# A change to a kernel

A Trainium2 kernel in raw Bass. Each change is traced through the code before it is run; then its result is given, and at the end why.

## The inputs

From the reference program:

~~~python
kernel_name = 'mk_adj_preln_d4_adj_r2_1ae990'
~~~

The reference program's inputs, by name, type and shape:

~~~text
x: float32 [1354, 256]
adj: int32 [1354, 1354]
L0_gnn_W: float32 [256, 256]
L1_gnn_W1: float32 [8, 256, 64]
L1_gnn_a1: float32 [8, 128]
L1_gnn_Wo: float32 [512, 256]
L1_gnn_ao: float32 [512]
L1_gnn_lin1_w: float32 [256, 512]
L1_gnn_lin1_b: float32 [512]
L1_gnn_lin2_w: float32 [512, 256]
L1_gnn_lin2_b: float32 [256]
L2_gnn_in_W: float32 [256, 256]
L2_gnn_in_b: float32 [256]
L2_gnn_out_W: float32 [256, 256]
L2_gnn_out_b: float32 [256]
L2_gnn_r_W: float32 [256, 768]
L2_gnn_r_b: float32 [256]
L2_gnn_z_W: float32 [256, 768]
L2_gnn_z_b: float32 [256]
L2_gnn_h_W: float32 [256, 768]
L2_gnn_h_b: float32 [256]
L2_gnn_o1_W: float32 [256, 256]
L2_gnn_o1_b: float32 [256]
L2_gnn_o2_W: float32 [256, 256]
L2_gnn_o2_b: float32 [256]
L3_gnn_W: float32 [256, 256]
L3_gnn_a: float32 [64]
L3_gnn_gamma: float32 [256]
L3_gnn_beta: float32 [256]
~~~

## The kernel

This version passes the check below. Parts that the changes do not touch are left out, as marked.

~~~python
import concourse.bass as bass
from concourse import mybir
from contextlib import ExitStack
F32 = mybir.dt.float32
F32R = mybir.dt.float32r
F16 = mybir.dt.float16
I32 = mybir.dt.int32
ALU = mybir.AluOpType
ACT = mybir.ActivationFunctionType
AX = mybir.AxisListType
RMAX = bass.bass_isa.ReduceOp.max
N, D = 1354, 256
NT = (N + 127) // 128
# ... lines 14 to 19 stand in the diff
        self.nc, self.ctx, self.tag, self.sems = nc, ctx, tag, []
    def sb(self, name, shape, dt):
        return self.ctx.enter_context(self.nc.sbuf_tensor(f"{self.tag}_{name}", shape, dt))
    def ps(self, name, shape, dt):
        return self.ctx.enter_context(self.nc.psum_tensor(f"{self.tag}_{name}", shape, dt))
    def sem(self, name):
        self.sems.append(self.nc.alloc_semaphore(f"{self.tag}_{name}"))
        return self.sems[-1]
    def block(self):
        self.ctx.callback(self.clear)
        return self.ctx.enter_context(self.nc.Block())
    def clear(self):
        self.nc.clear_and_free_semaphores(self.sems)
        self.nc.all_engine_barrier()
class Chain:
    def __init__(self, eng, sem):
        self.eng, self.sem, self.n = eng, sem, 0
    def done(self, ins):
        self.n += 1
        ins.then_inc(self.sem, 1)
    def wait(self):
        self.eng.wait_ge(self.sem, self.n)
    def step(self, ins):
        self.done(ins)
        self.wait()
def load_graph(nc, g, x_dram, adj_dram):
    with ExitStack() as ctx:
        s = Scope(nc, ctx, "load")
        NS = 3
        stage = s.sb("stage", [128, NS, N], I32)
        tp8 = [s.ps(f"tp8_{i}", [128, 8, 128], F16) for i in range(2)]
        tp3 = [s.ps(f"tp3_{i}", [128, NT - 8, 128], F16) for i in range(2)]
        arrived = [s.sem(f"arrived{i}") for i in range(NS)]
        x_in, cleared, ident_ok, even_ok, odd_ok, pad_ok = (
            s.sem(k) for k in ("x_in", "cleared", "ident_ok", "even_ok", "odd_ok", "pad_ok"))
        few = s.sb("few", [128, 3], F32)
        deg = [s.ps(f"deg{i}", [128, 512], F32) for i in range(3)]
        one16 = s.sb("one16", [128, 128], F16)
        turned, out8, out3, deg_mm, v = (s.sem(k) for k in ("turned", "out8", "out3", "deg_mm", "v"))
        block = s.block()
        def rows(t):
            return 128 if t < NT - 1 else TAIL
        @block.sync
        def _(sp):
            for t in range(NT):
                if t >= NS:
                    u = t - NS
                    sp.wait_ge(even_ok if u % 2 == 0 else odd_ok, u // 2 + 1)
                sp.dma_start(stage[0:rows(t), t % NS, :],
                             adj_dram[t * 128:t * 128 + rows(t), :]).then_inc(arrived[t % NS], 16)
        @block.gpsimd
        def _(pool):
            fills = [(g.A[:, :, N:NP], 0.0), (g.A[64:128, NT - 1, 0:N], 0.0), (g.x[64:128, NT - 1, :], 0.0),
                     (g.ident[:, :], 0.0), (g.ident16[:, :], 0.0), (g.ones[:, :], 1.0), (one16[:, :], 1.0)]
            for n, (region, value) in enumerate(fills):
                pool.memset(region, value).then_inc(cleared, 1)
                pool.wait_ge(cleared, n + 1)
            for m in (g.ident, g.ident16):
                pool.affine_select(out=m[:, :], in_=m[:, :], compare_op=ALU.not_equal, fill=1.0, base=0,
                                   pattern=[[-1, 128]], channel_multiplier=1).then_inc(ident_ok, 1)
            pool.wait_ge(ident_ok, 2)
            pool.tensor_copy(g.A[:, NT - 1, N:NP], g.ident16[:, TAIL:128]).then_inc(pad_ok, 1)
        def convert(eng, copy, t, ok):
            if t == NT - 1:
                eng.wait_ge(cleared, 7)
            eng.wait_ge(arrived[t % NS], 16 * (t // NS + 1))
            copy(g.A[0:rows(t), t, 0:N], stage[0:rows(t), t % NS, :]).then_inc(ok, 1)
        @block.scalar
        def _(act):
            act.dma_start(g.x[:, 0:NT - 1, :],
                          x_dram[0:(NT - 1) * 128, :].rearrange("(t p) f -> p t f", p=128)).then_inc(x_in, 16)
            act.wait_ge(cleared, 3)
            act.dma_start(g.x[0:TAIL, NT - 1, :], x_dram[(NT - 1) * 128:N, :]).then_inc(x_in, 16)
            for r in range(NT):
                if r % 2 == 1:
                    convert(act, lambda o, i: act.activation(o, i, ACT.Copy), r, odd_ok)
                if r >= 1:
                    act.wait_ge(turned, r)
                    act.activation(g.AT[:, 8:NT, (r - 1) * 128:r * 128], tp3[(r - 1) % 2][:, :, :],
                                   ACT.Copy).then_inc(out3, 1)
# ... lines 100 to 104 left out
        def _(dve):
# ... lines 106 to 114 left out
            for c, (a, w) in enumerate(CHV):
# ... lines 116 to 120 left out
        def _(pe):
# ... lines 122 to 135 left out
            for c, (a, w) in enumerate(CHV):
# ... lines 137 to 149 left out
def layernorm_relu(nc, g, tag, loads=()):
    with ExitStack() as ctx:
# ... lines 152 to 157 left out
        tp = [s.ps(f"tp{i}", [128, 2, 256], F32) for i in range(3)]
# ... lines 159 to 164 left out
        def _(dve):
# ... lines 166 to 177 left out
            for n, (a, k) in enumerate(pairs):
# ... lines 179 to 189 left out
        def _(pe):
            for n, (a, k) in enumerate(pairs):
# ... lines 192 to 199 left out
def cosine_attention(nc, g, wT):
    with ExitStack() as outer:
# ... lines 202 to 204 left out
        with ExitStack() as ctx:
# ... lines 206 to 209 left out
            bank = [s.ps(f"bank{i}", [128, 512], F32) for i in range(4)]
# ... lines 211 to 252 left out
def cosine_long(nc, g, wh, nsq):
    with ExitStack() as ctx:
# ... lines 255 to 258 left out
        diag = s.sb("diag", [128, NT, 128], F16)
        pt = [s.sb(f"pt{c}", [128, NT, CH[c][1]], F32) for c in range(3)]
        rsum = s.sb("rsum", [128, NT], F32)
        cosb = [s.ps(f"cosb{i}", [128, 512], F32) for i in range(4)]
        ag = [s.ps(f"ag{i}", [128, 512], F32) for i in range(4)]
# ... lines 264 to 274 left out
        def _(pe):
# ... lines 276 to 284 left out
            def cosines(c):
                a, w = CH[c]
                for t in range(NT):
# ... lines 288 to 290 left out
                    for q, (p, r) in enumerate(((0, 0), (0, 1), (1, 0))):
# ... lines 292 to 295 left out
            def add_up(c):
                for r in range(CH[c][0] // 128, (CH[c][0] + CH[c][1]) // 128):
                    if r >= 4:
                        pe.wait_ge(agg_out, r - 3)
                    off = r * 128 - CH[c][0]
                    for t in range(NT):
                        pe.wait_ge(pt_ok, NT * c + t + 1)
                        mm = pe.matmul(ag[r % 4][:, 0:D + 1], pt[c][:, t, off:off + 128], wh[:, t, :],
# ... lines 304 to 312 left out
        def _(act):
# ... lines 314 to 318 left out
            for c in range(3):
                w = CH[c][1]
# ... lines 321 to 325 left out
        def _(dve):
# ... lines 327 to 354 left out
            for c, (a, w) in enumerate(CH):
                for t in range(NT):
# ... lines 357 to 364 left out
                    for n, (lo, hi, m) in enumerate(pieces):
# ... lines 366 to 373 left out
def cosine_short(nc, g, wT, wh):
    with ExitStack() as ctx:
# ... lines 376 to 380 left out
        diag = s.sb("diag", [128, NT, 128], F16)
# ... lines 382 to 386 left out
        bank = [s.ps(f"bank{i}", [128, 512], F32) for i in range(8)]
# ... lines 388 to 397 left out
        def _(pe):
            for n, (m, c) in enumerate(blocks):
                a, w = CH[c]
# ... lines 401 to 416 left out
            for c, (a, w) in enumerate(CH):
# ... lines 418 to 423 left out
            for t in range(NT):
                for c, (a, w) in enumerate(CH):
# ... lines 426 to 442 left out
        def _(act):
            for n, (m, c) in enumerate(blocks):
                a, w = CH[c]
# ... lines 446 to 453 left out
            for c, (a, w) in enumerate(CH):
# ... lines 455 to 465 left out
        def _(dve):
# ... lines 467 to 482 left out
            for t in range(NT):
# ... lines 484 to 489 left out
                for c, (a, w) in enumerate(CH):
# ... lines 491 to 503 left out
def gat(nc, g, tag, inT, KT, space, H, O, val):
    w = space[:, 0:KT * H * O].rearrange("p (k o) -> p k o", o=H * O)
    ab = space[:, KT * H * O:(KT + 2) * H * O].rearrange("p (k o) -> p k o", o=H * O)
    with ExitStack() as ctx:
# ... lines 508 to 514 left out
        b.row = [s.sb(f"row{p}", [H, NP], F32R) for p in range(2)]
# ... lines 516 to 527 left out
def gat_prelude(nc, g, tag, inT, KT, w, ab, H, O, b):
    HO, V1 = H * O, O + 1
    val, wa = b.val, b.wa
    with ExitStack() as ctx:
# ... lines 532 to 546 left out
        sb_ = [s.ps(f"sb{i}", [128, 512], F32) for i in range(3)]
        ag = [s.ps(f"ag{i}", [128, 512], F32) for i in range(5)]
# ... lines 549 to 555 left out
        def _(pe):
# ... lines 557 to 566 left out
            for c, (a, wd) in enumerate(CH):
                for k in range(KT):
                    mm = pe.matmul(sb_[c][0:2 * H, 0:wd], wa[:, k, :], inT[:, k, a:a + wd],
# ... lines 570 to 584 left out
        def _(act):
# ... lines 586 to 599 left out
            for c, (a, wd) in enumerate(CH):
                ps = sb_[c][0:H, 0:wd]
                act.activation(ps, ps, ACT.Relu, bias=dcol[:, 0:1]).then_inc(relu_ok, 1)
                act.wait_ge(relu_ok, c + 1)
                act.activation(rowf[:, a:a + wd], ps, ACT.Exp, scale=-0.8).then_inc(exp_ok, 1)
            act.wait_ge(exp_ok, 3)
            act.activation(b.row[0][:, :], rowf[:, :], ACT.Copy).then_inc(hi_ok, 1)
# ... lines 607 to 610 left out
        def _(dve):
            c_ = Chain(dve, v)
            def peak(t):
                dve.wait_ge(val_ok, t + 1)
                for n, op in enumerate((ALU.max, ALU.min)):
                    dve.tensor_reduce(peaks[:, n, t:t + 1], vals[:, t, :, 0:O], axis=AX.XY, op=op).then_inc(peak_ok, 1)
            for n in range(2):
                for k in range(KT):
                    q = (n * KT + k) % 2
                    if n * KT + k >= 2:
                        dve.wait_ge(wa_ok, n * KT + k - 1)
                    c_.step(dve.tensor_tensor(prod[:, q, :], w[:, k, :], ab[:, n, :], ALU.mult))
                    dve.tensor_reduce(wa[:, k, n * H:(n + 1) * H], prod[:, q, :].rearrange("p (h o) -> p h o", h=H),
                                      axis=AX.X, op=ALU.add).then_inc(wa_ok, 1)
            if H > 1:
                vals = val[:, :, :].rearrange("p t (h o) -> p t h o", o=V1)
                c_.done(dve.memset(vals[:, :, :, O], 1.0))
                for t in range(early - 1):
                    peak(t)
            for c, (a, wd) in enumerate(CHV):
                dve.wait_ge(sd_mm, c + 1)
                ps = sb_[c][0:2 * H, 0:wd]
                c_.done(dve.tensor_reduce(tops[:, 0, c:c + 1], ps, axis=AX.X, op=ALU.max))
                c_.done(dve.tensor_reduce(tops[:, 1, c:c + 1], ps, axis=AX.X, op=ALU.min))
            c_.wait()
            c_.done(dve.tensor_reduce(top[:, 0:1], tops[:, 0, :], axis=AX.X, op=ALU.max))
            c_.step(dve.tensor_reduce(top[:, 1:2], tops[:, 1, :], axis=AX.X, op=ALU.min))
            c_.step(dve.tensor_tensor(top[:, 1:2], top[:, 0:1], top[:, 1:2], ALU.subtract))
            c_.step(dve.tensor_scalar(dtop[:, 0, :], g.ident[0:2 * H, 0:2 * H], top[:, 0:1], None, ALU.mult))
            dve.tensor_scalar(dtop[:, 1, :], g.ident[0:2 * H, 0:2 * H], top[:, 1:2], None,
                              ALU.mult).then_inc(top_ok, 1)
            dve.wait_ge(topb_mm, 1)
            dve.wait_ge(dn_mm, 1)
            c_.step(dve.tensor_copy(topb[:, :], ag[1][:, 0:4 * H]))
            c_.step(dve.tensor_copy(b.sd[:, :, :], ag[0][:, 0:NT * 2 * H].rearrange("p (t h) -> p t h", h=2 * H)))
            tb = topb[:, H:2 * H].unsqueeze(1).broadcast_to([128, NT, H])
            if H > 1:
                c_.step(dve.tensor_tensor(sn[:, :, :], b.sd[:, :, 0:H], tb, ALU.add))
                dve.tensor_scalar(sn[:, :, :], sn[:, :, :], 0.0, None, ALU.max).then_inc(dn_ok, 1)
            dve.tensor_tensor(dn[:, :, :], b.sd[:, :, H:2 * H], tb, ALU.subtract).then_inc(dn_ok, 1)
            c_.step(dve.tensor_tensor(dt[:, :], topb[0:H, H:2 * H], g.ident[0:H, 0:H], ALU.mult))
            dve.tensor_reduce(dcol[:, :], dt[:, :], axis=AX.X, op=ALU.add).then_inc(dcol_ok, 1)
            if H == 1:
                dve.wait_ge(f_ok, 2)
                for t in range(NT):
                    dve.wait_ge(wh_mm, t + 1)
                    c_.done(dve.tensor_copy(val[:, t, O:V1], b.f[:, t, 0, :]))
                    dve.tensor_tensor(val[:, t, 0:O], ag[2 + t % 3][:, 0:O], b.f[:, t, 0, :].broadcast_to([128, O]),
                                      ALU.mult).then_inc(val_ok, 1)
            else:
                for t in range(early - 1, NT):
                    peak(t)
                dve.wait_ge(peak_ok, 2 * NT)
                c_.done(dve.tensor_reduce(absmax[:, 0:1], peaks[:, 0, :], axis=AX.X, op=ALU.max))
                c_.step(dve.tensor_reduce(absmax[:, 1:2], peaks[:, 1, :], axis=AX.X, op=ALU.min))
                dve.scalar_tensor_tensor(out=absmax[:, 0:1], in0=absmax[:, 1:2], scalar=-1.0, in1=absmax[:, 0:1],
                                         op0=ALU.mult, op1=ALU.max).then_inc(max_ok, 1)
                dve.wait_ge(f_ok, 4)
                c_.step(dve.tensor_scalar(b.f[:, :, :, :], b.f[:, :, :, :], SCALE16, None, ALU.mult))
                dve.wait_ge(max_mm, 1)
                c_.step(dve.tensor_reduce(whmax[:, 0:1], ag[0][0:1, 0:128], axis=AX.X, op=ALU.max))
                c_.step(dve.tensor_scalar(whmax[:, 1:2], whmax[:, 0:1], WH_LOW, None, ALU.is_ge))
                c_.step(dve.tensor_scalar(whmax[:, 2:3], whmax[:, 0:1], WH_HIGH, None, ALU.is_le))
                c_.step(dve.tensor_tensor(whmax[:, 1:2], whmax[:, 1:2], whmax[:, 2:3], ALU.mult))
            c_.step(dve.tensor_reduce(ok[:, 0:1], topb[:, 3 * H:4 * H], axis=AX.X, op=ALU.max))
            c_.step(dve.tensor_scalar(ok[:, 0:1], ok[:, 0:1], SPREAD16 if H > 1 else SPREAD, None, ALU.is_le))
            c_.step(dve.tensor_scalar(ok[:, 1:2], g.fewest[:, 0:1], 0.5, None, ALU.is_gt))
            if H > 1:
                c_.step(dve.tensor_tensor(ok[0:1, 0:1], ok[0:1, 0:1], whmax[:, 1:2], ALU.mult))
            c_.step(dve.tensor_tensor(g.near[:, :], ok[0:1, 0:1], ok[0:1, 1:2], ALU.mult))
            dve.wait_ge(hi_ok, 1)
            c_.step(dve.tensor_tensor(b.row[1][:, :], rowf[:, :], b.row[0][:, :].bitcast(F32), ALU.subtract))
def hold(eng, sem, value, passed):
    eng.wait_ge(sem, value)
    eng.sem_inc(passed, 1)
def head_pairs(eng, H, body):
    with eng.Fori(0, H // 2 - 1) as pair:
        body(pair * 2, 0, 2)
        body(pair * 2 + 1, 1, 2)
    body(H - 2, 0, 1)
    body(H - 1, 1, 0)
# ... lines 692 to 701 stand in the diff
        sel = [s.sb(f"sel{e}", [H, 128], F32R) for e in range(2)]
# ... lines 703 to 711 stand in the diff
                               "agg_out", "sum_ok", "val_ok", "passed"))
        block = s.block()
        @block.sync
        def _(sp):
            sp.sem_inc(passed, 1)
# ... lines 717 to 733 stand in the diff
                        a, k = groups[n]
# ... lines 735 to 745 stand in the diff
                                               vv[e][:, t, 4:6, :], start=False, stop=t == NT - 1)
                        mm.then_inc(agg_mm, 1)
            head_pairs(pe, H, head)
        @block.gpsimd
        def _(pool):
            pool.sem_inc(agg_out, NG)
            pool.sem_inc(val_ok, 2)
            def select(h, e):
                src = g.ident[0:H, h:h + 1] if isinstance(h, int) else g.ident[0:H, bass.ds(h, 1)]
                pool.tensor_copy(sel[e][:, :], src.broadcast_to([H, 128])).then_inc(sel_ok, 1)
            def values(h, e):
                pool.tensor_tensor(vf[:, :, :, :],
                                   val[:, :, bass.ds(h * V1, V1)].unsqueeze(2).broadcast_to([128, NT, 2, V1]),
                                   b.f[:, :, :, bass.ds(h, 1)].broadcast_to([128, NT, 2, V1]),
                                   ALU.mult).then_inc(vf_ok, 1)
                pool.wait_ge(vhi_ok, h + 1)
                pool.tensor_tensor(vv[e][:, :, 1:6:4, :], vf[:, :, :, :], vv[e][:, :, 0:5:4, :],
                                   ALU.subtract).then_inc(vlo_ok, 1)
            def total(h, e):
                pool.wait_ge(val_ok, h + 2)
                pool.wait_ge(agg_out, NG * h + NG + NG)
                pool.tensor_tensor(both[:, :, :, :], parts[e][:, :, 0:4:2, :], parts[e][:, :, 1:4:2, :],
                                   ALU.add).then_inc(sum_ok, 1)
                hold(pool, sum_ok, 2 * h + 1, passed)
                pool.tensor_tensor(both[:, :, 0, :], both[:, :, 0, :],
                                   b.ri[:, :, bass.ds(h, 1)].broadcast_to([128, NT, V1]), ALU.mult).then_inc(sum_ok, 1)
                hold(pool, sum_ok, 2 * h + 2, passed)
                pool.tensor_tensor(val[:, :, bass.ds(h * V1, V1)], both[:, :, 0, :], both[:, :, 1, :],
                                   ALU.add).then_inc(val_ok, 1)
            select(0, 0)
            values(0, 0)
            select(1, 1)
            hold(pool, vlo_ok, 1, passed)
# ... lines 779 to 785 stand in the diff
                    hold(pool, vlo_ok, h + 2, passed)
                    hold(pool, val_ok, h + 3, passed)
                    values(h + 2, e)
            head_pairs(pool, H, head)
        @block.scalar
        def _(act):
            def high(h, e):
                act.wait_ge(vf_ok, h + 1)
                act.activation(vv[e][:, :, 0:5:4, :], vf[:, :, :, :], ACT.Copy).then_inc(vhi_ok, 1)
            def negate(h, e):
                act.wait_ge(vlo_ok, h + 1)
                act.activation(vv[e][:, :, 2:4, :], vv[e][:, :, 4:6, :], ACT.Copy, scale=-1.0).then_inc(vneg_ok, 1)
            high(0, 0)
# ... lines 799 to 805 stand in the diff
                        act.activation(parts[e][:, a:a + k, :, :],
                                       ag[n % NB][:, 0:k * 4 * V1].rearrange("p (i q o) -> p i q o", q=4, o=V1),
# ... lines 808 to 825 stand in the diff
def gat_one_head(nc, g, tag, O, b):
    V1 = O + 1
    NB = 4
    with ExitStack() as ctx:
        s = Scope(nc, ctx, tag)
        sel = s.sb("sel", [1, 128], F32R)
        row = g.hT[:, :, :].rearrange("p f i -> p (f i)")[:, 0:3 * 512].rearrange("p (c i) -> p c i", i=512)
        pt = [s.sb(f"pt{c}", [128, NT, CH[c][1]], F32) for c in range(3)]
        sb_ = [s.ps(f"sb{i}", [128, 512], F32) for i in range(3)]
        ag = [s.ps(f"ag{i}", [128, 512], F32) for i in range(NB)]
        sel_ok, s_mm, row_ok, pt_ok, agg_mm, agg_out, sp_passed = (
            s.sem(k) for k in ("sel_ok", "s_mm", "row_ok", "pt_ok", "agg_mm", "agg_out", "sp_passed"))
        block = s.block()
        @block.sync
        def _(sp):
            sp.sem_inc(sp_passed, 1)
        @block.gpsimd
        def _(pool):
            pool.tensor_copy(sel[:, :], g.ones[0:1, :]).then_inc(sel_ok, 1)
        @block.tensor
        def _(pe):
            pe.wait_ge(sel_ok, 1)
            for c, (a, wd) in enumerate(CH):
                pe.matmul(sb_[c][:, 0:wd], sel[:, :], b.row[0][:, a:a + wd], start=True, stop=False)
                pe.matmul(sb_[c][:, 0:wd], sel[:, :], b.row[1][:, a:a + wd], start=False, stop=True).then_inc(s_mm, 1)
            for r in range(NT):
                c = r // 4
                if r >= NB:
                    pe.wait_ge(agg_out, r - NB + 1)
                for t in range(NT):
                    if r % 4 == 0:
                        pe.wait_ge(pt_ok, NT * c + t + 1)
                    mm = pe.matmul(ag[r % NB][:, 0:V1], pt[c][:, t, (r % 4) * 128:(r % 4 + 1) * 128], b.val[:, t, :],
                                   start=t == 0, stop=t == NT - 1)
                mm.then_inc(agg_mm, 1)
        @block.scalar
        def _(act):
            for c, (a, wd) in enumerate(CH):
                act.wait_ge(s_mm, c + 1)
                act.activation(row[:, c, 0:wd], sb_[c][:, 0:wd], ACT.Copy).then_inc(row_ok, 1)
            for r in range(NT):
                act.wait_ge(agg_mm, r + 1)
                act.activation(g.sums1[:, r, :], ag[r % NB][:, 0:V1], ACT.Copy).then_inc(agg_out, 1)
        @block.vector
        def _(dve):
            for c, (a, wd) in enumerate(CH):
                dve.wait_ge(row_ok, c + 1)
                for t in range(NT):
                    dve.scalar_tensor_tensor(out=pt[c][:, t, :], in0=row[:, c, 0:wd], scalar=b.hj[:, t, 0:1],
                                             in1=g.AT[:, t, a:a + wd], op0=ALU.max, op1=ALU.mult).then_inc(pt_ok, 1)
NEG = -9e15
def gat_rowwise(nc, g, tag, inT, KT, w, H, O, b):
    V1, HO = O + 1, H * O
    val = b.val
    with ExitStack() as ctx:
        s = Scope(nc, ctx, tag)
        wab = s.sb("wab", [128, KT, 128], F32)
        vh = s.sb("vh", [128, NT, V1], F32)
        drow = s.sb("drow", [128, NP], F32)
        e = s.sb("e", [128, NP], F32)
        bias = s.sb("bias", [128, NP], F32)
        p = s.sb("p", [128, NP], F32)
        pT = s.sb("pT", [128, NT, 128], F32)
        neg, total, inv = (s.sb(k, [128, 1], F32) for k in ("neg", "total", "inv"))
        bank = [s.ps(f"bank{i}", [128, 512], F32) for i in range(8)]
        wh_mm, val_ok, copied, d_mm, d_ok, v, sc_ok, p_ok, pn_ok, t_mm, t_ok, a_mm, a_ok, passed = (
            s.sem(k) for k in ("wh_mm", "val_ok", "copied", "d_mm", "d_ok", "v", "sc_ok", "p_ok", "pn_ok",
                               "t_mm", "t_ok", "a_mm", "a_ok", "passed"))
        block = s.block()
        @block.sync
        def _(sp):
            sp.sem_inc(passed, 1)
        @block.gpsimd
        def _(pool):
            pool.memset(p[:, N:NP], 0.0).then_inc(copied, 1)
            pool.wait_ge(copied, 1)
            pool.wait_ge(val_ok, NT)
            pool.sem_inc(a_ok, 1)
            with pool.Fori(0, H) as h:
                pool.wait_ge(a_ok, NT * h + 1)
                pool.sem_inc(passed, 1)
# ... lines 907 to 909 left out
        def _(pe):
# ... lines 911 to 917 left out
            with pe.Fori(0, H) as h:
                pe.wait_ge(copied, 2 * h + 3)
                for c, (a, wd) in enumerate(CH):
                    for k in range(KT):
                        mm = pe.matmul(bank[2 + c][:, 0:wd], wab[:, k, :], inT[:, k, a:a + wd],
# ... lines 923 to 935 left out
        def _(act):
            with act.Fori(0, H) as h:
                for r in range(NT):
                    act.wait_ge(sc_ok, NT * h + r + 1)
                    act.activation(p[:, 0:N], e[:, 0:N], ACT.Exp, bias=neg[:, 0:1],
                                   accum_out=total[:, 0:1]).then_inc(p_ok, 1)
                    act.wait_ge(a_mm, NT * h + r + 1)
                    act.sem_inc(passed, 1)
# ... lines 944 to 946 left out
        def _(dve):
# ... lines 948 to 956 left out
            with dve.Fori(0, H) as h:
                for c, (a, wd) in enumerate(CH):
                    dve.wait_ge(d_mm, 3 * h + c + 1)
                    dve.tensor_copy(drow[:, a:a + wd], bank[2 + c][:, 0:wd]).then_inc(d_ok, 1)
                dve.wait_ge(d_ok, 3 * h + 3)
                for r in range(NT):
# ... lines 963 to 972 left out
                    dve.tensor_reduce(neg[:, :], e[:, 0:N], axis=AX.X, op=ALU.max).then_inc(v, 1)
                    dve.wait_ge(v, base + 5)
                    dve.tensor_scalar(neg[:, :], neg[:, :], -1.0, None, ALU.mult).then_inc(sc_ok, 1)
# ... lines 976 to 984 left out
def normalise_elu(nc, g, tag, raw, H, O, outT, loads=()):
    HO, V1 = H * O, O + 1
    F = HO // 128
    with ExitStack() as ctx:
# ... lines 989 to 991 left out
        tp = [s.ps(f"tp{i}", [128, F, 128], F32) for i in range(3)]
        v, neg_ok, exp_ok, y_ok, turned, out = (s.sem(k) for k in ("v", "neg_ok", "exp_ok", "y_ok", "turned", "out"))
# ... lines 994 to 996 left out
        def _(dve):
# ... lines 998 to 1008 left out
            for t in range(NT):
# ... lines 1010 to 1014 left out
                dve.tensor_scalar(e[:, b, :], xn[:, b, :], 0.0, None, ALU.min).then_inc(neg_ok, 1)
# ... lines 1016 to 1019 left out
        def _(act):
            for t in range(NT + 1):
                if t < NT:
                    act.wait_ge(neg_ok, t + 1)
# ... lines 1024 to 1037 left out
def mlp(nc, g, tag, inT, weights, func, check_symmetry=False):
    w1, b1, w2, b2 = weights
    F = w2.shape[1]
    with ExitStack() as ctx:
        s = Scope(nc, ctx, tag)
        z = s.sb("z", [128, F, NP], F32)
        bank = [s.ps(f"bank{i}", [128, 512], F32) for i in range(8)]
# ... lines 1045 to 1047 left out
        if check_symmetry:
            diff = s.sb("diff", [128, NT, N], F16)
# ... lines 1050 to 1056 left out
        def _(pe):
            for n, (c, m) in enumerate(blocks):
                a, w = CH[c]
# ... lines 1060 to 1074 left out
        def _(act):
            for n, (c, m) in enumerate(blocks):
                a, w = CH[c]
# ... lines 1078 to 1097 left out
def gated_network(nc, g, d, tag, sides):
    with ExitStack() as ctx:
# ... lines 1100 to 1103 left out
        nm = [s.sb(f"nm{i}", [128, NT, D], F16) for i in range(2)]
        gate_weights(nc, g, d, tag, sides, gw, bw, deg, nm)
        gated_steps(nc, g, tag, sides, gw, bw, deg, nm)
def gate_weights(nc, g, d, tag, sides, gw, bw, deg, nm):
    with ExitStack() as ctx:
# ... lines 1109 to 1115 left out
        dlhs = s.sb("dlhs", [128, 2, 6], F16)
        dl1 = s.sb("dl1", [1, 6], F16)
        one16 = s.sb("one16", [1, 512], F16)
# ... lines 1119 to 1122 left out
        bank = [s.ps(f"bank{i}", [128, 512], F32) for i in range(8)]
# ... lines 1124 to 1127 left out
        HALF = 3 * D // 2
# ... lines 1129 to 1132 left out
        def _(sp):
            for i, name in enumerate(("in_W", "out_W")):
                sp.dma_start(win[:, i, :, :], d[name].rearrange("(k p) o -> p k o", p=128)).then_inc(w_in, 16)
            for i, name in enumerate(("r_WT", "z_WT", "h_WT")):
                sp.dma_start(wst[:, :, i * D:(i + 1) * D],
                             d[name].rearrange("(k p) o -> p k o", p=128)).then_inc(w_in, 16)
            for i, name in enumerate(("in_b", "out_b")):
                sp.dma_start(bcol[:, i, :], d[name]).then_inc(w_in, 16)
            for i, name in enumerate(("r_b", "z_b", "h_b")):
# ... lines 1142 to 1162 left out
        def _(pe):
            pe.wait_ge(lhs_ok, 13)
            for c, (a, w) in enumerate(CHV):
# ... lines 1166 to 1189 left out
            for n, (side, k, half) in enumerate(prods):
# ... lines 1191 to 1193 left out
                for i, (sd, o) in enumerate(terms):
# ... lines 1195 to 1199 left out
        def _(act):
# ... lines 1201 to 1206 left out
            for n, (side, k, half) in enumerate(prods):
# ... lines 1208 to 1211 left out
        def _(dve):
# ... lines 1213 to 1215 left out
            for q, (a, w) in enumerate(CHV):
# ... lines 1217 to 1226 left out
            for half in range(2):
                cols = slice(half * HALF, (half + 1) * HALF)
                ps = bank[4 + half][0:6, 0:HALF]
                dve.wait_ge(b_mm, half + 1)
                c.step(dve.tensor_copy(bhi[:, cols], ps))
                c.step(dve.tensor_tensor(blo[:, cols], ps, bhi[:, cols].bitcast(F32), ALU.subtract))
# ... lines 1233 to 1235 left out
            for n, (side, k, half) in enumerate(prods):
# ... lines 1237 to 1240 left out
def gated_steps(nc, g, tag, sides, gw, bw, deg, nm):
# ... lines 1242 to 1245 left out
    with ExitStack() as ctx:
# ... lines 1247 to 1252 left out
        sums = [s.ps(f"sums{i}", [128, 512], F32) for i in range(2)]
        gate = [s.ps(f"gate{i}", [128, 512], F32) for i in range(6)]
# ... lines 1255 to 1263 left out
        number = {u: n for n, u in enumerate(uses)}
# ... lines 1265 to 1278 left out
        def _(pe):
# ... lines 1280 to 1309 left out
            def gates(step, c, turn_last_chunk):
                a, w = CHV[c]
                G = 3 * step + c
# ... lines 1313 to 1317 left out
                pe.wait_ge(st_lo, G + 1)
                for m in range(6):
                    pe.wait_ge(gate_out, 6 * G + m + 1)
# ... lines 1321 to 1327 left out
                pe.wait_ge(rs_lo, G + 1)
# ... lines 1329 to 1361 left out
        def _(act):
# ... lines 1363 to 1372 left out
            def state_high(step, c):
                a, w = CHV[c]
                G = 3 * step + c
                act.wait_ge(rz_mm, 4 * G + 4)
                act.activation(st[0][:, :, 0:w], g.hT[:, :, a:a + w], ACT.Copy).then_inc(st_hi, 1)
            def gates(step, c, turn_last_chunk):
                w = CHV[c][1]
                G = 3 * step + c
                for m in range(4):
                    act.wait_ge(rz_mm, 4 * G + m + 5)
                    if m == 2:
                        act.wait_ge(upd, 3 * G + 1)
                    act.activation((r, z)[m // 2][:, m % 2, 0:w], gate[m][:, 0:w], ACT.Sigmoid).then_inc(gate_out, 1)
                    if m == 1:
                        act.wait_ge(rs_ok, G + 1)
# ... lines 1388 to 1392 left out
                for m in range(2):
                    act.wait_ge(h_mm, 2 * G + m + 3)
# ... lines 1395 to 1422 left out
        def _(dve):
# ... lines 1424 to 1437 left out
            def reset(step, c):
                a, w = CHV[c]
                G = 3 * step + c
                dve.wait_ge(gate_out, 6 * G + 2 + 6)
                dve.tensor_tensor(rsf[:, :, 0:w], r[:, :, 0:w], g.hT[:, :, a:a + w], ALU.mult).then_inc(rs_ok, 1)
                dve.wait_ge(rs_hi, G + 1)
                dve.tensor_tensor(rs[1][:, :, 0:w], rsf[:, :, 0:w], rs[0][:, :, 0:w].bitcast(F32),
                                  ALU.subtract).then_inc(rs_lo, 1)
            def update(step, c):
                a, w = CHV[c]
                G = 3 * step + c
                dve.wait_ge(gate_out, 6 * G + 6 + 6)
                old = g.hT[:, :, a:a + w]
                dve.tensor_tensor(ht[:, :, 0:w], ht[:, :, 0:w], old, ALU.subtract).then_inc(upd, 1)
                dve.wait_ge(upd, 3 * G + 2)
                dve.tensor_tensor(ht[:, :, 0:w], ht[:, :, 0:w], z[:, :, 0:w], ALU.mult).then_inc(upd, 1)
                dve.wait_ge(upd, 3 * G + 3)
                dve.tensor_tensor(old, old, ht[:, :, 0:w], ALU.add).then_inc(new_ok, 1)
                dve.wait_ge(new_ok, G + 1)
# ... lines 1457 to 1491 left out
def batchnorm_out(nc, g, raw, H, O, gamma_dram, beta_dram, out_dram):
    V1 = O + 1
    with ExitStack() as ctx:
# ... lines 1495 to 1501 left out
        bank = [s.ps(f"bank{i}", [128, 512], F32) for i in range(2)]
# ... lines 1503 to 1516 left out
        def _(pe):
            for b, (src, ok) in enumerate(((hp, hp_ok), (sq, sq_ok))):
# ... lines 1519 to 1557 left out
def program(nc, d, out):
    with ExitStack() as ctx:
        s = Scope(nc, ctx, "g")
        g = Graph()
        g.A = s.sb("A", [128, NT, NP], F16)
        g.AT = s.sb("AT", [128, NT, NP], F16)
# ... lines 1564 to 1566 left out
        g.ident16 = s.sb("ident16", [128, 128], F16)
# ... lines 1568 to 1571 left out
        def attention_weights(scope, name, KT, H, O, w_dram, ai_dram, aj_dram):
# ... lines 1573 to 1575 left out
            for n, a in enumerate((ai_dram, aj_dram)):
# ... lines 1577 to 1652 left out
~~~

## The check

Each version is built for the chip and then run in the instruction-level simulator with its race detector on. The run must end, and the outputs must be finite and agree with the reference within bounds. A version can fail by a data race, a semaphore race, a deadlock, NaN or inf, wrong values, a read of memory that it has not written, or a refusal by the build. The simulator fills memory that was never written with NaN and refuses most reads of bytes that still belong to an earlier tile. The race detector takes semaphore waits and drains, with what follows from them, as order. Queue order serves between TensorE's matmuls and transposes, except in the row-tile case below; on another engine it does not order a compute instruction's write after an earlier compute instruction's read, whatever the distance. It also counts as data races, when nothing orders them, two engines on one PSUM bank and 32-partition quadrant, reads included; two matmuls from different row tiles of one tiling mode into one bank and quadrant; and two Pool instructions in which different Q7 cores both read or both write the same 16 partitions, the cores being counted from each operand's start partition. A wait on an engine's compute instruction covers its earlier compute instructions. Most reads of SBUF or PSUM bytes last written under another tensor's name are refused, padding included.

## Change 1, to the kernel above

~~~diff
--- before.py
+++ after.py
@@ -14,6 +14,7 @@
 NP = NT * 128
 TAIL = N - (NT - 1) * 128
 CH = [(0, 512), (512, 512), (1024, NP - 1024)]
+HALVES = [(0, (NT + 1) // 2 * 128), ((NT + 1) // 2 * 128, NT // 2 * 128)]
 CHV = [(0, 512), (512, 512), (1024, N - 1024)]
 class Scope:
     def __init__(self, nc, ctx, tag):
@@ -692,10 +693,10 @@
 def gat_heads(nc, g, tag, H, O, b, space):
     V1 = O + 1
     G = 2 if 8 * V1 <= 512 else 1
-    groups = [(a, k) for c in CH for a in range(c[0] // 128, (c[0] + c[1]) // 128, G)
+    groups = [(a, k) for c in HALVES for a in range(c[0] // 128, (c[0] + c[1]) // 128, G)
               for k in (min(G, (c[0] + c[1]) // 128 - a),)]
     NG, NB = len(groups), 4
-    in_chunk = [[n for n, (a, k) in enumerate(groups) if c[0] <= a * 128 < c[0] + c[1]] for c in CH]
+    in_chunk = [[n for n, (a, k) in enumerate(groups) if c[0] <= a * 128 < c[0] + c[1]] for c in HALVES]
     val, hj = b.val, b.hj
     with ExitStack() as ctx:
         s = Scope(nc, ctx, tag)
@@ -703,9 +704,9 @@
         vf = g.hT[:, :, :].rearrange("p f i -> p (f i)")[:, 0:NT * 2 * V1].rearrange("p (t q o) -> p t q o", q=2, o=V1)
         both = space[:, 0:NT * 2 * V1].rearrange("p (t q o) -> p t q o", q=2, o=V1)
         vv = [s.sb(f"vv{e}", [128, NT, 6, V1], F16) for e in range(2)]
-        neg = [s.sb(f"neg{c}", [128, NT, CH[c][1]], F16) for c in range(3)]
+        neg = [s.sb(f"neg{c}", [128, NT, HALVES[c][1]], F16) for c in range(2)]
         parts = [s.sb(f"parts{e}", [128, NT, 4, V1], F32) for e in range(2)]
-        row = [s.ps(f"row{i}", [128, 512], F32) for i in range(3)]
+        row = [s.ps(f"row{i}", [128, 2, 512], F32) for i in range(2)]
         ag = [s.ps(f"ag{i}", [128, 512], F32) for i in range(NB)]
         sel_ok, vf_ok, vhi_ok, vlo_ok, vneg_ok, row_mm, neg_ok, agg_mm, agg_out, sum_ok, val_ok, passed = (
             s.sem(k) for k in ("sel_ok", "vf_ok", "vhi_ok", "vlo_ok", "vneg_ok", "row_mm", "neg_ok", "agg_mm",
@@ -717,17 +718,20 @@
         @block.tensor
         def _(pe):
             def rows(h, e, c):
-                a, wd = CH[c]
+                a, wd = HALVES[c]
                 pe.wait_ge(sel_ok, h + 1)
                 if not (isinstance(h, int) and h == 0):
-                    pe.wait_ge(neg_ok, 3 * NT * (h - 1) + NT * (c + 1))
-                pe.matmul(row[c][:, 0:wd], sel[e][:, :], b.row[0][:, a:a + wd], start=True, stop=False)
-                pe.matmul(row[c][:, 0:wd], sel[e][:, :], b.row[1][:, a:a + wd], start=False, stop=True).then_inc(row_mm, 1)
-            for c in range(3):
+                    pe.wait_ge(neg_ok, 2 * NT * (h - 1) + NT * (c + 1))
+                for q, n in enumerate((512, wd - 512)):
+                    for p in range(2):
+                        mm = pe.matmul(row[c][:, q, 0:n], sel[e][:, :], b.row[p][:, a + q * 512:a + q * 512 + n],
+                                       start=p == 0, stop=p == 1)
+                mm.then_inc(row_mm, 1)
+            for c in range(2):
                 rows(0, 0, c)
             def head(h, e, follow):
                 pe.wait_ge(vneg_ok, h + 1)
-                for c in range(3):
+                for c in range(2):
                     if follow:
                         rows(h + 1, 1 - e, c)
                     for n in in_chunk[c]:
@@ -735,11 +739,11 @@
                         last = n - NB if n >= NB else max(m for m in range(NG) if m % NB == n % NB) - NG
                         pe.wait_ge(agg_out, NG * h + last + 1 + NG)
                         for i in range(k):
-                            off = (a + i) * 128 - CH[c][0]
+                            off = (a + i) * 128 - HALVES[c][0]
                             out = ag[n % NB][:, i * 4 * V1:(i + 1) * 4 * V1]
                             for t in range(NT):
                                 if n == in_chunk[c][0] and i == 0:
-                                    pe.wait_ge(neg_ok, 3 * NT * h + NT * c + t + 1)
+                                    pe.wait_ge(neg_ok, 2 * NT * h + NT * c + t + 1)
                                 pe.matmul(out, neg[c][:, t, off:off + 128], vv[e][:, t, 0:4, :],
                                           start=t == 0, stop=False)
                                 mm = pe.matmul(out[:, 2 * V1:4 * V1], g.AT[:, t, (a + i) * 128:(a + i + 1) * 128],
@@ -779,7 +783,7 @@
             values(1, 1)
             def head(h, e, follow):
                 if follow == 2:
-                    hold(pool, row_mm, 3 * (h + 1), passed)
+                    hold(pool, row_mm, 2 * (h + 1), passed)
                     select(h + 2, e)
                 total(h, e)
                 if follow == 2:
@@ -799,7 +803,7 @@
             negate(0, 0)
             def head(h, e, follow):
                 act.wait_ge(val_ok, h + 1)
-                for c in range(3):
+                for c in range(2):
                     for n in in_chunk[c]:
                         a, k = groups[n]
                         act.wait_ge(agg_mm, NG * h + n + 1)
@@ -808,18 +812,18 @@
                                        ACT.Copy).then_inc(agg_out, 1)
                     if follow and c == 0:
                         high(h + 1, 1 - e)
-                    if follow and c == 1:
-                        negate(h + 1, 1 - e)
+                        if n == in_chunk[1][1] and follow:
+                            negate(h + 1, 1 - e)
             head_pairs(act, H, head)
         @block.vector
         def _(dve):
             def head(h, e, follow):
-                for c in range(3):
-                    a, wd = CH[c]
-                    dve.wait_ge(row_mm, 3 * h + c + 1)
+                for c in range(2):
+                    a, wd = HALVES[c]
+                    dve.wait_ge(row_mm, 2 * h + c + 1)
                     dve.wait_ge(agg_out, NG * h + in_chunk[c][-1] + 1)
                     for t in range(NT):
-                        dve.scalar_tensor_tensor(out=neg[c][:, t, :], in0=row[c][:, 0:wd],
+                        dve.scalar_tensor_tensor(out=neg[c][:, t, :], in0=row[c][:, :, :].rearrange("p q i -> p (q i)")[:, 0:wd],
                                                  scalar=hj[:, t, bass.ds(h, 1)], in1=g.AT[:, t, a:a + wd],
                                                  op0=ALU.is_ge, op1=ALU.mult).then_inc(neg_ok, 1)
             head_pairs(dve, H, head)
~~~

### Trace

1. The hunks in order.
 - Constants: adds `HALVES`. With N = 1354, NT = 11 and NP = 1408 it is [(0, 768), (768, 640)].
 - `groups` and `in_chunk` in `gat_heads` use `HALVES` instead of `CH`.
 - `neg` becomes two F16 buffers (768 and 640 columns). `row` becomes two PSUM tensors of [128, 2, 512] F32.
 - PE `rows`: four matmuls per chunk over q and p, `row_mm` once per chunk, and the `neg_ok` wait rescaled from 3·NT to 2·NT.
 - PE `head`: two chunks, new `off`, new `neg_ok` wait.
 - Pool: the `row_mm` wait is 2(h+1).
 - ACT: two chunks, and the call of `negate` moves under a new condition.
 - DVE: two chunks, `row_mm` wait 2h+c+1, and `in0` is a flattened view over two banks.

2. Groups. If 8·V1 <= 512 then G = 2, giving starts 0, 2, 4 in the first half and 6, 8, 10 in the second, the last with k = 1. NG = 6 and `in_chunk` = [[0,1,2],[3,4,5]]. With G = 1, NG = 11 and `in_chunk` = [[0..5],[6..10]]. Do the group numbers still cover all 11 row tiles once? They do in both cases, and `in_chunk[1][1]` exists (4 or 7).

3. Space. `row` takes 4 KiB per partition per tensor, which is two banks, so two tensors take 4 banks; `ag` takes 4 with `NB` = 4. The total is 8 of 8. `gat_prelude` itself opens 3 + 5 = 8 banks in its own `ExitStack`, so a passing version that enters it inside `gat` leaves no PSUM tensor held outside. `neg` stays at 11·1408·2 bytes. Space closes.

4. Matmul shapes. `for q, n in enumerate((512, wd - 512))` gives n = 512 and 256 for c = 0, and 512 and 128 for c = 1. Sources run a + q·512 to a + q·512 + n: 0–512, 512–768, 768–1280, 1280–1408. All lie within NP. Each output `row[c][:, q, 0:n]` stays in one bank, with its own `start` on p = 0 and `stop` on p = 1. The final `mm.then_inc(row_mm, 1)` covers the three earlier matmuls, since the Trainium skill says matmuls complete in program order. Columns read by DVE, `[:, 0:wd]` of the flattened view, are exactly the columns written: 512 + 256 and 512 + 128.

5. The new DVE operand. `row[c][:, :, :].rearrange("p q i -> p (q i)")[:, 0:wd]` is contiguous along the partition and crosses a bank boundary. The Trainium skill's advanced-details page states that one instruction can read several PSUM banks. Only one tensor input is in PSUM, since `in1` is `g.AT`. Does it meet PE in a bank? PE rewrites `row[c]` for head h only after `neg_ok` >= 2·NT·(h-1) + NT·(c+1). For h = 1, c = 0 that is 11, the end of DVE's head 0 chunk 0; for c = 1 it is 22. The other chunk lies in other banks. This closes.

6. Other counts. PE in head 0 waits for `neg_ok` 1..11 in chunk 0 and 12..22 in chunk 1; in head 1 chunk 0 it starts at 23. DVE increments 22 times per head. Pool's `hold(pool, row_mm, 2 * (h + 1), passed)` is 2 at h = 0, reached after `rows(0, 0, 0)` and `rows(0, 0, 1)`, so `sel[0]` may be overwritten then. DVE's wait `NG * h + in_chunk[c][-1] + 1` on `agg_out`, which Pool seeds with NG, means that the preceding head's chunk has been evacuated, so `neg[c]` is no longer being read. `off` for c = 1 starts at 6·128 - 768 = 0 and ends at 512, inside 640. These close.

7. The moved `negate`. The old lines were two sibling tests after the loop over n: `if follow and c == 0:` with `high`, and `if follow and c == 1:` with `negate`. The new line `if n == in_chunk[1][1] and follow:` has the indentation of `high(h + 1, 1 - e)`, so it belongs to the body of `if follow and c == 0:`. Is it ever true? That body runs after the loop over `in_chunk[0]`, where n keeps its last value: 2 with G = 2, or 5 with G = 1. `in_chunk[1][1]` is 4 or 7. The two are never equal, and n is a Python integer, so the test is settled as the program is traced. `negate(h + 1, 1 - e)` is not emitted for any head.

8. Could another call supply it? `negate(0, 0)` before the heads raises `vneg_ok` to 1. The printed ACT code has no other call, and the increment sits only in `negate`: `.then_inc(vneg_ok, 1)`. So `vneg_ok` stays at 1.

9. Running it. In head 0, PE's `pe.wait_ge(vneg_ok, h + 1)` is met by 1. PE issues `rows(1, 1, 0)`, the chunk 0 aggregation, `rows(1, 1, 1)` and the chunk 1 aggregation. ACT evacuates chunk 0 and issues `high(1, 1)`, for which Pool's `values(1, 1)` supplies `vf_ok` = 2; `vhi_ok` becomes 2, and Pool writes the low parts. ACT evacuates chunk 1. Pool runs `total(0, 0)` and, where a head h + 2 exists, begins `values(2, 0)`.

10. In head 1, PE reaches `pe.wait_ge(vneg_ok, 2)`. The value is 1 and nothing raises it. ACT passes `val_ok` >= 2 and stops at `agg_mm` >= NG + 1, which needs PE. DVE can complete head 1's masks from rows already written, then stops for later rows or ends. Pool waits in `values(2, 0)` for `vhi_ok` 3, or in `total(1, 1)` for `agg_out`; both need ACT to advance. All remaining work depends on PE's wait. The two bodies after the `Fori` hold the same wait.

11. Does anything fail earlier? In head 0 `vv[0]` is negated by `negate(0, 0)`, and `vv[1][:, :, 2:4, :]`, which never gets written, would be read only behind the wait that blocks. An uninitialised read is therefore not reached. The lines that choose between `gat_heads` and the row-wise path are left out; the hang needs the heads path to be taken, which is the ordinary path when `g.near` holds.

12. Forecast: the renumbered chunks, the banks and the two-bank read close. The nested `negate` leaves `vneg_ok` one short for head 1 on every schedule, so the tensor queue waits for ever and the run ends as a deadlock.

Verdict before the run: it deadlocks (chance of passing: 3 in 100).

### Result

The version deadlocked.

~~~text
DeadlockException: Deadlock detected!
simulate(): machine quiescent with 7 timeline(s) still parked — deadlock:
  The program has branches, so an instruction said to be still to come may never run.
  Core 0: PE is stuck at I-3063 (RegisterAlu, just before kernel.py:727): gat8h_vneg_ok (Sem104) is 1 and must be >= 2. Everything found on this core that adds to it has run; ACT I-4145 (Activation, kernel.py:801) is the last in program order.
  Core 0: DVE is stuck at I-15549 (FusedRegOps, just before kernel.py:826): gat8h_row_mm (Sem105) is 4 and must be >= 5. PE I-2713 (Matmult, kernel.py:727) adds 1 on each pass of its loop, and PE is stuck in that loop at I-3063; 5 more instructions would add to it.
  Core 0: SP is stuck at I-4588 (EventSemaphore): barrier_Pool_Activation_PE_DVE_SP_release (Sem97) is 0 and must be >= 1. PL I-4591 (EventSemaphore, just before kernel.py:33) would add 4, but comes 38 instructions after I-4066, where PL is stuck; 37 more instructions would add to it.
  Core 0: ACT is stuck at I-4212 (Activation, kernel.py:810): gat8h_agg_mm (Sem107) is 11 and must be >= 12. PE I-2771 (Matmult, kernel.py:749) adds 1 on each pass of its loop, and PE is stuck in that loop at I-3063; 43 more instructions would add to it.
  Core 0: PL is stuck at I-4066 (TensorTensor, kernel.py:766): gat8h_vhi_ok (Sem102) is 2 and must be >= 3. ACT I-4185 (Activation, kernel.py:798) adds 1 on each pass of its loop, and ACT is stuck in that loop at I-4212; 2 more instructions would add to it.
~~~

## Trying a fix

Step 7 found this fault. PE's `gat8h_vneg_ok` at 1 against 2 is step 10's wait; the ACT, DVE and Pool lines follow from it. `agg_mm` 11 against 12 shows NG = 11, so `in_chunk[1][1]` is 7. The test must stand inside the loop over `n`.

~~~diff
--- before.py
+++ after.py
@@ -811,8 +811,8 @@
                                        ag[n % NB][:, 0:k * 4 * V1].rearrange("p (i q o) -> p i q o", q=4, o=V1),
                                        ACT.Copy).then_inc(agg_out, 1)
+                        if n == in_chunk[1][1] and follow:
+                            negate(h + 1, 1 - e)
                     if follow and c == 0:
                         high(h + 1, 1 - e)
-                        if n == in_chunk[1][1] and follow:
-                            negate(h + 1, 1 - e)
             head_pairs(act, H, head)
         @block.vector
~~~

Pool's `values(h + 1)` precedes `total(h)`, so `vlo_ok` can reach h + 2 without the remaining groups, and `vneg_ok` reaches h + 2. The planes written by `negate` were last read in head h - 1, which the `agg_mm` wait covers. The remaining risk is a race in later heads, first reached now; the recounted `neg_ok`, `row_mm` and `agg_out` waits make it small. Chance of passing: 90 in 100.

The patched version passed the check.

The run confirms that the patched version ends and raises no race in the later heads; it was not run on a chip. The patch cures the fault: `negate` is emitted once per followed head, and nothing of the change is given up. A call after the `n` loop under `if follow and c == 1:`, as before the change, would also supply the increment, but only behind the last groups of the chunk.

## Why change 1 failed

The deciding rule comes from the code and the message: a wait needs an increment that is emitted. Before the change `if follow and c == 1:` stood beside the test for chunk 0 and gave each followed head its `negate`. The Trainium skill's page on hangs names unsatisfiable semaphore waits as a cause, so a chip would hang too (not run).

The trace in hindsight. The forecast was right. Steps 7 and 8 decided it, and both hold.

It settles step 10's alternatives too: Pool stopped in `values(2, 0)`, and DVE finished head 1's masks before it stopped for later rows. It also confirms that the heads path was taken, which step 11 left open because the choosing lines are left out.

Step 3's bank total partly rested on left-out lines of `gat`. The patched version keeps the same buffers, was built and passed. It also bears out steps 4 to 6, since it ran the renumbered chunks and the two-bank read through every head.

To carry over. When a call moves from a per-chunk branch to a condition on a group index, evaluate that condition with the loop variable's actual value at that indentation, and count the call's semaphore increments against its waits for the second head.
